# A change to a kernel

A Trainium2 kernel in raw Bass. Each change is traced through the code before it is run; then its result is given, and at the end why.

## The kernel

This version passes the check below.

~~~python
import concourse.bass as bass
from concourse import mybir
from contextlib import ExitStack
P = 128
F = 32
D = 32
C = 128
HALF = F // 2
ROT = HALF // 2
PAIRS = HALF * (HALF - 1) // 2
EXT = HALF + ROT
Q = P // D
BB = P // Q
UB = 8
UNITS = BB // UB
GB = 4
HJ = F // 4
BANK = 512
EMB_RING = 2
def build(nc, ids, tables, W0, W1, W_top1, b_top1, W_top2, b_top2, W_top3, dense, identity, out, scratch):
    fp32, i32 = mybir.dt.float32, mybir.dt.int32
    ALU, ACT = mybir.AluOpType, mybir.ActivationFunctionType
    B = ids.shape[0]
    TILES = B // P
    NX = dense.shape[1]
    H1, H2 = W_top1.shape[1], W_top2.shape[1]
    M1, M2 = H1 // P, H2 // P
    ctx = ExitStack()
    with ctx:
        def sb(name, shape, dt=fp32):
            return ctx.enter_context(nc.sbuf_tensor(name, shape, dt))
        def sem(name):
            return ctx.enter_context(nc.semaphore(name))
        def view(handle, offset, dims, part=None):
            whole = handle[tuple(slice(None) for _ in handle.shape)] if part is None else \
                handle[(slice(*part),) + tuple(slice(None) for _ in handle.shape[1:])]
            return bass.AP(whole.tensor, whole.offset + offset, [list(whole.ap[0])] + dims)
        idx = sb("idx", [P, TILES, F], i32)
        emb = sb("emb", [P, EMB_RING, F * D])
        ET = sb("ET", [P, 2, EXT, BB])
        z = sb("z", [P, 2, UB, 2 * PAIRS])
        z2 = sb("z2", [P, 2, UB, 2 * F])
        E = sb("E", [P, 2, UB, Q * F])
        tri = sb("tri", [P, 2, F, P])
        tsg = sb("tsg", [P, 2, HJ, P])
        V = sb("V", [P, 2, F, C])
        VS = sb("VS", [P, HJ, C])
        W0g = sb("W0g", [P, HJ, C])
        w0 = sb("w0", [P, F * F // P, C])
        w1 = sb("w1", [P, F, C])
        w0T = sb("w0T", [P, F * F])
        w0sym = sb("w0sym", [P, 2, HALF, EXT])
        w0pair = sb("w0pair", [P, 2, PAIRS])
        w0x = sb("w0x", [P, 2, HALF, HALF])
        corr1 = sb("corr1", [P, HALF, C])
        corr2 = sb("corr2", [P, HALF, C])
        corrS = sb("corrS", [P, HJ, C])
        ident = sb("ident", [P, P])
        dense_in = sb("dense_in", [P, TILES, NX])
        denseT = sb("denseT", [NX, B])
        wt1 = sb("wt1", [P, 2, H1])
        wt1d = sb("wt1d", [NX, H1])
        wt2 = sb("wt2", [P, M1, H2])
        wt3 = sb("wt3", [P, M2])
        bt1 = sb("bt1", [P, M1])
        bt2 = sb("bt2", [P, M2])
        x = sb("x", [P, 2, P])
        xd = sb("xd", [NX, P])
        h1 = sb("h1", [P, M1, P])
        h2 = sb("h2", [P, M2, P])
        yrow = sb("yrow", [1, B])
        cross = tri
        def bank(name):
            return ctx.enter_context(nc.psum_tensor(name, [P, BANK], fp32))
        pair_ps = [[bank(f"pair{s}_{c}") for c in range(2)] for s in range(2)]
        sg_ps = [bank(f"sg_{c}") for c in range(2)]
        acc_ps = bank("acc")
        hid_ps = bank("hid")
        setup_ps = [pair_ps[0][0], pair_ps[0][1], pair_ps[1][0], pair_ps[1][1], sg_ps[0], sg_ps[1]]
        ids_loaded = sem("ids_loaded")
        w0_loaded = sem("w0_loaded")
        ident_loaded = sem("ident_loaded")
        w1_loaded = [sem(f"w1_loaded{s}") for s in range(2)]
        small_loaded = sem("small_loaded")
        dense_loaded = sem("dense_loaded")
        gathered = [sem(f"gathered{i}") for i in range(EMB_RING)]
        setup_mm = sem("setup_mm")
        setup_act = sem("setup_act")
        setup_dve = sem("setup_dve")
        w0sym_ready = sem("w0sym_ready")
        w0prep_ready = sem("w0prep_ready")
        corrS_zero = sem("corrS_zero")
        E_zero = sem("E_zero")
        cross_stored = [sem(f"cross_stored{s}") for s in range(2)]
        corr_loaded = [sem(f"corr_loaded{s}") for s in range(2)]
        v_half = sem("v_half")
        vs_ready = sem("vs_ready")
        et_ready = sem("et_ready")
        z_ready = sem("z_ready")
        e_ready = sem("e_ready")
        t_formed = sem("t_formed")
        t_act = sem("t_act")
        t_dve = sem("t_dve")
        acc_ready = sem("acc_ready")
        x_ready = sem("x_ready")
        h1_mm = sem("h1_mm")
        h1_ready = sem("h1_ready")
        h2_mm = sem("h2_mm")
        h2_ready = sem("h2_ready")
        y_mm = sem("y_mm")
        y_ready = sem("y_ready")
        y_stored = sem("y_stored")
        N_W0T = F * F // BANK
        N_DENSE = N_W0T
        N_CROSS = N_DENSE + 1
        WPB = BANK // C
        CROSS_BANKS = 2 * 2 * HALF // WPB
        N_MAIN = N_CROSS + CROSS_BANKS
        N_SQ = N_MAIN + 2 * F // WPB
        N_SETUP = N_SQ + HJ // WPB
        def act_banks(n):
            return n // 2 + 1
        def dve_banks(n):
            return (n + 1) // 2
        def cross_bank(s, r, w):
            return N_CROSS + (s * 2 + r) * (HALF // WPB) + w
        SMALL = 7
        CORR_DMAS = 2 * ROT + 2
        block = ctx.enter_context(nc.Block())
        @block.sync
        def _(sp):
            sp.dma_start(idx[:, :, :], ids.rearrange("(t p) f -> p t f", p=P)).then_inc(ids_loaded, 16)
            sp.dma_start(w0[:, :, :], W0.rearrange("(t p) c -> p t c", p=P)).then_inc(w0_loaded, 16)
            sp.dma_start(ident[:, :], identity).then_inc(ident_loaded, 16)
            for s in range(2):
                sp.dma_start(w1[:, s * HALF:(s + 1) * HALF, :],
                             W1.rearrange("(h m) j -> m h j", m=C)[:, s * HALF:(s + 1) * HALF, :]).then_inc(w1_loaded[s], 16)
            for t in range(TILES):
                sp.dma_start(dense_in[:, t, :],
                             dense[t * P:(t + 1) * P, :].rearrange("(q b) n -> b q n", q=Q)).then_inc(dense_loaded, 16)
            for j in range(4):
                sp.dma_start(W0g[32 * j:32 * j + F, :, :],
                             W0.rearrange("(f j h) c -> j f h c", j=4, h=HJ)[j]).then_inc(small_loaded, 16)
            sp.dma_start(wt1[:, :, :], W_top1[0:2 * C, :].rearrange("(k p) n -> p k n", p=P)).then_inc(small_loaded, 16)
            sp.dma_start(wt1d[:, :], W_top1[2 * C:2 * C + NX, :]).then_inc(small_loaded, 16)
            sp.dma_start(wt2[:, :, :], W_top2.rearrange("(k p) n -> p k n", p=P)).then_inc(small_loaded, 16)
            sp.dma_start(wt3[:, :], W_top3).then_inc(small_loaded, 16)
            sp.dma_start(bt1[:, :], b_top1).then_inc(small_loaded, 16)
            sp.dma_start(bt2[:, :], b_top2).then_inc(small_loaded, 16)
            for s in range(2):
                for r in range(2):
                    sp.wait_ge(setup_act, act_banks(cross_bank(s, r, HALF // WPB - 1)))
                    sp.wait_ge(setup_dve, dve_banks(cross_bank(s, r, HALF // WPB - 1)))
                    rows = scratch[s][r * ROT:(r + 1) * ROT, :, :, :].rearrange("o t w j -> (o t) w j")
                    src = view(cross, (s * 2 + r) * HALF * C, [[C, HALF], [1, C]])
                    sp.dma_start(rows[:, 0:HALF, :], src).then_inc(cross_stored[s], 16)
                    sp.dma_start(rows[:, HALF:EXT, :], view(cross, (s * 2 + r) * HALF * C, [[C, ROT], [1, C]]))\
                      .then_inc(cross_stored[s], 16)
                    if r == 0:
                        again = scratch[s][HALF:EXT, :, :, :].rearrange("o t w j -> (o t) w j")
                        sp.dma_start(again[:, 0:HALF, :], src).then_inc(cross_stored[s], 16)
            so, st, sw = HALF * EXT * C, EXT * C, C
            for s in range(2):
                sp.wait_ge(cross_stored[s], 16 * 5)
                if s == 0:
                    sp.wait_ge(corrS_zero, 1)
                else:
                    sp.wait_ge(v_half, 2)
                whole = scratch[s][:, :, :, :]
                for k in range(1, ROT + 1):
                    n = HALF if k < ROT else ROT
                    part = (k - 1) * HALF
                    for dst, off in ((corr1, k * so), (corr2, k * sw)):
                        sp.dma_start(dst[part:part + n, :, :],
                                     bass.AP(whole.tensor, off, [[so + sw, n], [st, HALF], [1, C]]))\
                          .then_inc(corr_loaded[s], 16)
                for jj in range(2):
                    j = 2 * (1 - s) + jj
                    sp.dma_start(corrS[32 * j + s * HALF:32 * j + s * HALF + HALF, :, :],
                                 bass.AP(whole.tensor, jj * HJ * st, [[so + sw, HALF], [st, HJ], [1, C]]))\
                      .then_inc(corr_loaded[s], 16)
            sp.wait_ge(y_ready, TILES)
            sp.dma_start(out.rearrange("b o -> o b"), yrow[0:1, :]).then_inc(y_stored, 16)
            sp.wait_ge(y_stored, 16)
        @block.gpsimd
        def _(pool):
            pool.wait_ge(ids_loaded, 16)
            for t in range(TILES):
                if t >= EMB_RING:
                    pool.wait_ge(et_ready, t - EMB_RING + 1)
                for f in range(F):
                    pool.indirect_dma_start(
                        out=emb[:, t % EMB_RING, f * D:(f + 1) * D], out_offset=None, in_=tables[f][:, :],
                        in_offset=bass.IndirectOffsetOnAxis(ap=idx[:, t, f:f + 1], axis=0),
                    ).then_inc(gathered[t % EMB_RING], 16)
        @block.scalar
        def _(act):
            def setup_copy(n, dst, rows=P):
                act.wait_ge(setup_mm, n + 1)
                nc.scalar.copy(dst, setup_ps[n % 6][0:rows, :]).then_inc(setup_act, 1)
            def spread(u, ring, count):
                for q in range(Q):
                    lo, hi = q * D, (q + 1) * D
                    nc.scalar.copy(view(E, ring * UB * Q * F + q * F, [[Q * F, UB], [HALF, 2], [1, HALF]], (lo, hi)),
                                   view(ET, u * UB, [[1, UB], [EXT * BB, 2], [BB, HALF]], (lo, hi)))
                nc.scalar.copy(view(z2, ring * UB * 2 * F + F, [[2 * F, UB], [HALF, 2], [1, HALF]]),
                               view(ET, u * UB, [[1, UB], [EXT * BB, 2], [BB, HALF]])).then_inc(e_ready, 1)
            def empty(u, c, group):
                col = (u * UB + c * GB) * Q
                act.wait_ge(t_formed, group)
                nc.scalar.copy(view(tri, col, [[1, GB * Q], [P, F]], (0, PAIRS)),
                               view(pair_ps[0][c], 0, [[F, GB * Q], [1, F]], (0, PAIRS)))
                nc.scalar.copy(view(tsg, col, [[HJ * P, 2], [1, GB * Q], [P, HJ]]),
                               view(sg_ps[c], 0, [[GB * Q * HJ, 2], [HJ, GB * Q], [1, HJ]])).then_inc(t_act, 1)
            def mlp_input(t):
                act.wait_ge(acc_ready, t + 1)
                nc.scalar.copy(xd[:, :], denseT[:, bass.ts(t, P)])
                nc.scalar.copy(x[:, :, :], acc_ps[:, 0:2 * P].rearrange("p (k b) -> p k b", k=2)).then_inc(x_ready, 1)
            def mlp_hidden1(t):
                act.wait_ge(h1_mm, t + 1)
                for m in range(M1):
                    last = nc.scalar.activation(h1[:, m, :], hid_ps[:, m * P:(m + 1) * P], ACT.Relu, bias=bt1[:, m:m + 1])
                last.then_inc(h1_ready, 1)
            def mlp_hidden2(t):
                act.wait_ge(h2_mm, t + 1)
                for m in range(M2):
                    last = nc.scalar.activation(h2[:, m, :], acc_ps[:, (2 + m) * P:(3 + m) * P], ACT.Relu, bias=bt2[:, m:m + 1])
                last.then_inc(h2_ready, 1)
            def mlp_output(t):
                act.wait_ge(y_mm, t + 1)
                nc.scalar.copy(yrow[0:1, bass.ts(t, P)].rearrange("o (q b) -> o b q", q=Q),
                               hid_ps[0:1, 0:P].rearrange("o (b q) -> o b q", q=Q)).then_inc(y_ready, 1)
            def tile(t, first):
                act.wait_ge(et_ready, t + 1)
                for u in range(UNITS):
                    if not (first and u < 2):
                        act.wait_ge(t_formed, 2 * (t * UNITS + u) - 2)
                    spread(u, u % 2, None)
                    if not first:
                        if u == 1:
                            mlp_input(t - 1)
                        if u == 3:
                            mlp_hidden1(t - 1)
                    if u >= 1:
                        for c in range(2):
                            empty(u - 1, c, 2 * (t * UNITS + u - 1) + c + 1)
                if not first:
                    mlp_hidden2(t - 1)
                for c in range(2):
                    empty(UNITS - 1, c, 2 * (t * UNITS + UNITS - 1) + c + 1)
                if not first:
                    mlp_output(t - 1)
            setup_copy(0, w0T[:, 0:BANK])
            setup_copy(N_DENSE, denseT[:, :], NX)
            for n in range(N_CROSS, N_MAIN):
                if n % 2 == 0:
                    setup_copy(n, view(cross, (n - N_CROSS) * BANK, [[1, BANK]]))
            for n in range(N_MAIN, N_SQ):
                if n % 2 == 0:
                    setup_copy(n, view(V, (n - N_MAIN) * BANK, [[1, BANK]], (0, PAIRS)), PAIRS)
            for n in range(N_SQ, N_SETUP):
                if n % 2 == 0:
                    setup_copy(n, view(VS, (n - N_SQ) * BANK, [[1, BANK]]))
            act.wait_ge(E_zero, 1)
            for s in range(2):
                act.wait_ge(cross_stored[s], 16 * 5)
            act.wait_ge(small_loaded, 16 * (SMALL + 3))
            tile(0, True)
            with act.Fori(1, TILES) as t:
                tile(t, False)
            mlp_input(TILES - 1)
            mlp_hidden1(TILES - 1)
            mlp_hidden2(TILES - 1)
            mlp_output(TILES - 1)
        @block.vector
        def _(dve):
            def setup_copy(n, dst, rows=P):
                dve.wait_ge(setup_mm, n + 1)
                nc.vector.tensor_copy(dst, setup_ps[n % 6][0:rows, :]).then_inc(setup_dve, 1)
            def add_corrections(s):
                own = V[0:PAIRS, s, (1 - s) * HALF:(2 - s) * HALF, :]
                dve.wait_ge(corr_loaded[s], 16 * CORR_DMAS)
                for n, corr in enumerate((corr1, corr2)):
                    nc.vector.tensor_tensor(own, own, corr[0:PAIRS, :, :], ALU.add).then_inc(v_half, 1)
                    dve.wait_ge(v_half, 2 * s + n + 1)
            def transpose_tile(t, slot, gathers):
                dve.wait_ge(gathered[slot], gathers)
                for s in range(2):
                    nc.vector.transpose(view(ET, s * EXT * BB, [[1, HALF * BB]]), emb[:, slot, s * HALF * D:(s + 1) * HALF * D])
                    last = nc.vector.transpose(view(ET, (s * EXT + HALF) * BB, [[1, ROT * BB]]),
                                               emb[:, slot, s * HALF * D:(s * HALF + ROT) * D])
                last.then_inc(et_ready, 1)
                dve.wait_ge(et_ready, t + 1)
            def products(u, ring):
                o = u * UB
                for s in range(2):
                    nc.vector.tensor_tensor(
                        view(z, ring * UB * 2 * PAIRS + s * PAIRS, [[2 * PAIRS, UB], [HALF, ROT - 1], [1, HALF]]),
                        view(ET, s * EXT * BB + o, [[1, UB], [0, ROT - 1], [BB, HALF]]),
                        view(ET, s * EXT * BB + BB + o, [[1, UB], [BB, ROT - 1], [BB, HALF]]), ALU.mult)
                nc.vector.tensor_tensor(
                    view(z, ring * UB * 2 * PAIRS + HALF * (ROT - 1), [[2 * PAIRS, UB], [PAIRS, 2], [1, ROT]]),
                    view(ET, o, [[1, UB], [EXT * BB, 2], [BB, ROT]]),
                    view(ET, ROT * BB + o, [[1, UB], [EXT * BB, 2], [BB, ROT]]), ALU.mult)
                e = view(ET, o, [[1, UB], [EXT * BB, 2], [BB, HALF]])
                nc.vector.tensor_tensor(view(z2, ring * UB * 2 * F, [[2 * F, UB], [HALF, 2], [1, HALF]]),
                                        e, e, ALU.mult).then_inc(z_ready, 1)
            def empty(u, c, group):
                col = (u * UB + c * GB) * Q
                dve.wait_ge(t_formed, group)
                nc.vector.tensor_copy(view(tri, F * P + col, [[1, GB * Q], [P, F]], (0, PAIRS)),
                                      view(pair_ps[1][c], 0, [[F, GB * Q], [1, F]], (0, PAIRS))).then_inc(t_dve, 1)
            def tile(t, slot, gathers, first):
                if not first:
                    dve.wait_ge(e_ready, t * UNITS)
                transpose_tile(t, slot, gathers)
                for u in range(UNITS):
                    if not (first and u < 2):
                        dve.wait_ge(t_formed, 2 * (t * UNITS + u) - 2)
                    products(u, u % 2)
                    if u >= 1:
                        for c in range(2):
                            empty(u - 1, c, 2 * (t * UNITS + u - 1) + c + 1)
                for c in range(2):
                    empty(UNITS - 1, c, 2 * (t * UNITS + UNITS - 1) + c + 1)
            nc.vector.memset(E[:, :, :, :], 0.0).then_inc(E_zero, 1)
            nc.vector.memset(corrS[:, :, :], 0.0).then_inc(corrS_zero, 1)
            setup_copy(1, w0T[:, BANK:2 * BANK])
            dve.wait_ge(setup_act, 1)
            dve.wait_ge(setup_dve, 1)
            for s in range(2):
                o = s * HALF * (F + 1)
                nc.vector.tensor_tensor(w0x[:, s, :, :],
                                        view(w0T, s * HALF * F + (1 - s) * HALF, [[F, HALF], [1, HALF]]),
                                        view(w0T, (1 - s) * HALF * F + s * HALF, [[1, HALF], [F, HALF]]), ALU.add)
                for q0, q1 in ((0, HALF), (HALF, EXT)):
                    n = q1 - q0
                    last = nc.vector.tensor_tensor(w0sym[:, s, :, q0:q1], view(w0T, o, [[F, HALF], [1, n]]),
                                                   view(w0T, o, [[1, HALF], [F, n]]), ALU.add)
            last.then_inc(w0sym_ready, 1)
            dve.wait_ge(w0sym_ready, 1)
            for s in range(2):
                nc.vector.tensor_copy(view(w0pair, s * PAIRS, [[HALF, ROT - 1], [1, HALF]]),
                                      view(w0sym, s * HALF * EXT + 1, [[1, ROT - 1], [EXT + 1, HALF]]))
                last = nc.vector.tensor_copy(view(w0pair, s * PAIRS + HALF * (ROT - 1), [[1, ROT]]),
                                             view(w0sym, s * HALF * EXT + ROT, [[EXT + 1, ROT]]))
            last.then_inc(w0prep_ready, 1)
            for n in range(N_CROSS, N_MAIN):
                if n % 2 == 1:
                    setup_copy(n, view(cross, (n - N_CROSS) * BANK, [[1, BANK]]))
            for n in range(N_MAIN, N_SQ):
                if n % 2 == 1:
                    setup_copy(n, view(V, (n - N_MAIN) * BANK, [[1, BANK]], (0, PAIRS)), PAIRS)
            for n in range(N_SQ, N_SETUP):
                if n % 2 == 1:
                    setup_copy(n, view(VS, (n - N_SQ) * BANK, [[1, BANK]]))
            dve.wait_ge(setup_act, act_banks(N_SETUP - 1))
            dve.wait_ge(setup_dve, dve_banks(N_SETUP - 1))
            for s in range(2):
                dve.wait_ge(cross_stored[s], 16 * 5)
            add_corrections(0)
            tile(0, 0, 16 * F, True)
            add_corrections(1)
            nc.vector.tensor_tensor(VS[:, :, :], VS[:, :, :], corrS[:, :, :], ALU.add).then_inc(vs_ready, 1)
            tile(1, 1, 16 * F, False)
            with dve.Fori(1, TILES // EMB_RING) as i:
                for slot in range(EMB_RING):
                    tile(i * EMB_RING + slot, slot, (i + 1) * (16 * F), False)
        @block.tensor
        def _(pe):
            def setup_bank(n):
                if n >= 6:
                    if n % 2 == 0:
                        pe.wait_ge(setup_act, act_banks(n - 6))
                    else:
                        pe.wait_ge(setup_dve, dve_banks(n - 6))
                return setup_ps[n % 6]
            def form(u, t, first):
                ring = u % 2
                pe.wait_ge(z_ready, t * UNITS + u + 1)
                pe.wait_ge(e_ready, t * UNITS + u + 1)
                for c in range(2):
                    if not (first and u == 0):
                        pe.wait_ge(t_act, 2 * (t * UNITS + u) + c - 1)
                        pe.wait_ge(t_dve, 2 * (t * UNITS + u) + c - 1)
                    for b in range(GB):
                        bb = c * GB + b
                        for s in range(2):
                            nc.tensor.matmul(pair_ps[s][c][0:PAIRS, b * Q * F:(b + 1) * Q * F],
                                             z[:, ring, bb, s * PAIRS:(s + 1) * PAIRS], E[:, ring, bb, :],
                                             start=True, stop=True)
                    for b in range(GB):
                        bb = c * GB + b
                        for g in range(2):
                            for j in range(4):
                                o = (g * GB + b) * Q * HJ
                                last = nc.tensor.matmul(
                                    sg_ps[c][32 * j:32 * j + F, o:o + Q * HJ], z2[:, ring, bb, g * F:(g + 1) * F],
                                    view(E, (ring * UB + bb) * Q * F + j * HJ, [[F, Q], [1, HJ]]), start=True, stop=True)
                    last.then_inc(t_formed, 1)
            def contract(t, wait_v, between):
                pe.wait_ge(t_act, 2 * UNITS * (t + 1))
                pe.wait_ge(t_dve, 2 * UNITS * (t + 1))
                if wait_v:
                    pe.wait_ge(v_half, 2)
                for s in range(2):
                    if wait_v and s == 1:
                        pe.wait_ge(v_half, 4)
                    for h in range(F):
                        nc.tensor.matmul(acc_ps[:, P:2 * P], V[0:PAIRS, s, h, :], tri[0:PAIRS, s, h, :],
                                         start=(s == 0 and h == 0), stop=False)
                    if s == 0 and between:
                        between()
                if wait_v:
                    pe.wait_ge(vs_ready, 1)
                for h in range(HJ):
                    nc.tensor.matmul(acc_ps[:, P:2 * P], VS[:, h, :], tsg[:, 0, h, :], start=False, stop=(h == HJ - 1))
                for h in range(HJ):
                    last = nc.tensor.matmul(acc_ps[:, 0:P], W0g[:, h, :], tsg[:, 1, h, :], start=(h == 0), stop=(h == HJ - 1))
                last.then_inc(acc_ready, 1)
            def mlp1(t):
                pe.wait_ge(x_ready, t + 1)
                for m in range(M1):
                    o = hid_ps[:, m * P:(m + 1) * P]
                    for k in range(2):
                        nc.tensor.matmul(o, wt1[:, k, m * P:(m + 1) * P], x[:, k, :], start=(k == 0), stop=False)
                    last = nc.tensor.matmul(o, wt1d[:, m * P:(m + 1) * P], xd[:, :], start=False, stop=True)
                last.then_inc(h1_mm, 1)
            def mlp2(t):
                pe.wait_ge(h1_ready, t + 1)
                for m in range(M2):
                    for k in range(M1):
                        last = nc.tensor.matmul(acc_ps[:, (2 + m) * P:(3 + m) * P], wt2[:, k, m * P:(m + 1) * P],
                                                h1[:, k, :], start=(k == 0), stop=(k == M1 - 1))
                last.then_inc(h2_mm, 1)
            def mlp3(t):
                pe.wait_ge(h2_ready, t + 1)
                for k in range(M2):
                    last = nc.tensor.matmul(hid_ps[0:1, 0:P], wt3[:, k:k + 1], h2[:, k, :], start=(k == 0), stop=(k == M2 - 1))
                last.then_inc(y_mm, 1)
            pe.wait_ge(ident_loaded, 16)
            pe.wait_ge(w0_loaded, 16)
            for n in range(N_W0T):
                for i in range(BANK // P):
                    last = nc.tensor.transpose(setup_ps[n][:, i * P:(i + 1) * P], w0[:, n * (BANK // P) + i, :], ident[:, :])
                last.then_inc(setup_mm, 1)
            pe.wait_ge(dense_loaded, 16 * TILES)
            for t in range(TILES):
                last = nc.tensor.transpose(setup_ps[N_DENSE][0:NX, t * P:(t + 1) * P], dense_in[:, t, :], ident[:, :])
            last.then_inc(setup_mm, 1)
            pe.wait_ge(w0prep_ready, 1)
            for s in range(2):
                pe.wait_ge(w1_loaded[s], 16)
                for r in range(2):
                    for w in range(HALF // WPB):
                        n = cross_bank(s, r, w)
                        nc.tensor.matmul(setup_bank(n)[:, :], w0x[:, s, r * ROT:(r + 1) * ROT, :].rearrange("m o t -> m (o t)"),
                                         w1[:, s * HALF + w * WPB:s * HALF + (w + 1) * WPB, :].rearrange("m w j -> m (w j)"),
                                         start=True, stop=True).then_inc(setup_mm, 1)
            for s in range(2):
                for h in range(F // WPB):
                    n = N_MAIN + s * (F // WPB) + h
                    nc.tensor.matmul(setup_bank(n)[0:PAIRS, :], w0pair[:, s, :],
                                     w1[:, h * WPB:(h + 1) * WPB, :].rearrange("m w j -> m (w j)"),
                                     start=True, stop=True).then_inc(setup_mm, 1)
            for i in range(HJ // WPB):
                ps = setup_bank(N_SQ + i)
                for j in range(4):
                    h = j * HJ + i * WPB
                    last = nc.tensor.matmul(ps[32 * j:32 * j + F, :], w0T[:, 0:F * F:F + 1],
                                            w1[:, h:h + WPB, :].rearrange("m w j -> m (w j)"), start=True, stop=True)
                last.then_inc(setup_mm, 1)
            pe.wait_ge(setup_act, act_banks(N_SETUP - 1))
            pe.wait_ge(setup_dve, dve_banks(N_SETUP - 1))
            pe.wait_ge(small_loaded, 16 * (SMALL + 3))
            for u in range(UNITS):
                form(u, 0, True)
            contract(0, True, None)
            with pe.Fori(1, TILES) as t:
                form(0, t, False)
                form(1, t, False)
                mlp1(t - 1)
                form(2, t, False)
                form(3, t, False)
                mlp2(t - 1)
                contract(t, False, lambda: mlp3(t - 1))
            mlp1(TILES - 1)
            mlp2(TILES - 1)
            mlp3(TILES - 1)
def kernel(**inputs):
    import numpy as np
    import concourse.bacc as bacc
    from concourse.bass_utils import run_bass_kernel_spmd
    nc = bacc.Bacc("TRN2", target_bir_lowering=False, num_devices=1)
    arrays = {}
    def given(name, array):
        array = np.ascontiguousarray(array)
        arrays[name] = array
        return nc.dram_tensor(name, array.shape, mybir.dt.from_np(array.dtype), kind="ExternalInput").ap()
    ids = given("ids_in", inputs["ids"])
    tables = [given(f"tbl_{f}_in", inputs[f"tbl_{f}"]) for f in range(F)]
    by_partition = {name: np.asarray(inputs[name]).reshape(-1, P).T for name in ("b_top1", "b_top2", "W_top3")}
    args = [given(name + "_in", by_partition.get(name, inputs[name])) for name in
            ("L0_rec_W0", "L0_rec_W1", "W_top1", "b_top1", "W_top2", "b_top2", "W_top3", "dense_ctx")]
    identity = given("identity_in", np.eye(P, dtype=np.float32))
    out = nc.dram_tensor("out_y", (ids.shape[0], 1), mybir.dt.float32, kind="ExternalOutput").ap()
    scratch = [nc.dram_tensor(f"cross_scratch{s}", (EXT, HALF, EXT, C), mybir.dt.float32, kind="Internal").ap()
               for s in range(2)]
    build(nc, ids, tables, *args, identity, out, scratch)
    result = run_bass_kernel_spmd(nc, [arrays], core_ids=[0])
    return result.results[0]["out_y"]
~~~

## The check

Each version is built for the chip and then run in the instruction-level simulator with its race detector on. The run must end, and the outputs must be finite and agree with the reference within bounds. A version can fail by a data race, a semaphore race, a deadlock, NaN or inf, wrong values, a read of memory that it has not written, or a refusal by the build. The simulator fills memory that was never written with NaN and refuses most reads of bytes that still belong to an earlier tile.

## Change 1, to the kernel above

~~~diff
--- before.py
+++ after.py
@@ -15,6 +15,7 @@
 UNITS = BB // UB
 GB = 4
 HJ = F // 4
+H_OF_BLOCK = [0, HALF, HJ, HALF + HJ]
 BANK = 512
 EMB_RING = 2
 def build(nc, ids, tables, W0, W1, W_top1, b_top1, W_top2, b_top2, W_top3, dense, identity, out, scratch):
@@ -77,10 +78,13 @@
         acc_ps = bank("acc")
         hid_ps = bank("hid")
         setup_ps = [pair_ps[0][0], pair_ps[0][1], pair_ps[1][0], pair_ps[1][1], sg_ps[0], sg_ps[1]]
+        def sg_copy(g, part, c, col):
+            return (view(tsg, g * HJ * P + col, [[1, GB * Q], [P, HJ]], (64 * part, 64 * part + 64)),
+                    view(sg_ps[c], part * HJ, [[HALF, GB * Q], [1, HJ]], (64 * g, 64 * g + 64)))
         ids_loaded = sem("ids_loaded")
         w0_loaded = sem("w0_loaded")
         ident_loaded = sem("ident_loaded")
-        w1_loaded = [sem(f"w1_loaded{s}") for s in range(2)]
+        w1_loaded = [sem(f"w1_loaded{n}") for n in range(F * C // BANK)]
         small_loaded = sem("small_loaded")
         dense_loaded = sem("dense_loaded")
         gathered = [sem(f"gathered{i}") for i in range(EMB_RING)]
@@ -132,15 +136,15 @@
             sp.dma_start(idx[:, :, :], ids.rearrange("(t p) f -> p t f", p=P)).then_inc(ids_loaded, 16)
             sp.dma_start(w0[:, :, :], W0.rearrange("(t p) c -> p t c", p=P)).then_inc(w0_loaded, 16)
             sp.dma_start(ident[:, :], identity).then_inc(ident_loaded, 16)
-            for s in range(2):
-                sp.dma_start(w1[:, s * HALF:(s + 1) * HALF, :],
-                             W1.rearrange("(h m) j -> m h j", m=C)[:, s * HALF:(s + 1) * HALF, :]).then_inc(w1_loaded[s], 16)
+            for n in range(2 * HALF // WPB):
+                sp.dma_start(w1[:, n * WPB:(n + 1) * WPB, :],
+                             W1.rearrange("(h m) j -> m h j", m=C)[:, n * WPB:(n + 1) * WPB, :]).then_inc(w1_loaded[n], 16)
             for t in range(TILES):
                 sp.dma_start(dense_in[:, t, :],
                              dense[t * P:(t + 1) * P, :].rearrange("(q b) n -> b q n", q=Q)).then_inc(dense_loaded, 16)
-            for j in range(4):
+            for j, h in enumerate(H_OF_BLOCK):
                 sp.dma_start(W0g[32 * j:32 * j + F, :, :],
-                             W0.rearrange("(f j h) c -> j f h c", j=4, h=HJ)[j]).then_inc(small_loaded, 16)
+                             W0.rearrange("(f h) c -> f h c", h=F)[:, h:h + HJ, :]).then_inc(small_loaded, 16)
             sp.dma_start(wt1[:, :, :], W_top1[0:2 * C, :].rearrange("(k p) n -> p k n", p=P)).then_inc(small_loaded, 16)
             sp.dma_start(wt1d[:, :], W_top1[2 * C:2 * C + NX, :]).then_inc(small_loaded, 16)
             sp.dma_start(wt2[:, :, :], W_top2.rearrange("(k p) n -> p k n", p=P)).then_inc(small_loaded, 16)
@@ -175,7 +179,7 @@
                                      bass.AP(whole.tensor, off, [[so + sw, n], [st, HALF], [1, C]]))\
                           .then_inc(corr_loaded[s], 16)
                 for jj in range(2):
-                    j = 2 * (1 - s) + jj
+                    j = 2 * jj + 1 - s
                     sp.dma_start(corrS[32 * j + s * HALF:32 * j + s * HALF + HALF, :, :],
                                  bass.AP(whole.tensor, jj * HJ * st, [[so + sw, HALF], [st, HJ], [1, C]]))\
                       .then_inc(corr_loaded[s], 16)
@@ -208,10 +212,10 @@
             def empty(u, c, group):
                 col = (u * UB + c * GB) * Q
                 act.wait_ge(t_formed, group)
+                for part in range(2):
+                    nc.scalar.copy(*sg_copy(0, part, c, col))
                 nc.scalar.copy(view(tri, col, [[1, GB * Q], [P, F]], (0, PAIRS)),
-                               view(pair_ps[0][c], 0, [[F, GB * Q], [1, F]], (0, PAIRS)))
-                nc.scalar.copy(view(tsg, col, [[HJ * P, 2], [1, GB * Q], [P, HJ]]),
-                               view(sg_ps[c], 0, [[GB * Q * HJ, 2], [HJ, GB * Q], [1, HJ]])).then_inc(t_act, 1)
+                               view(pair_ps[0][c], 0, [[F, GB * Q], [1, F]], (0, PAIRS))).then_inc(t_act, 1)
             def mlp_input(t):
                 act.wait_ge(acc_ready, t + 1)
                 nc.scalar.copy(xd[:, :], denseT[:, bass.ts(t, P)])
@@ -244,11 +248,10 @@
                     if u >= 1:
                         for c in range(2):
                             empty(u - 1, c, 2 * (t * UNITS + u - 1) + c + 1)
-                if not first:
-                    mlp_hidden2(t - 1)
                 for c in range(2):
                     empty(UNITS - 1, c, 2 * (t * UNITS + UNITS - 1) + c + 1)
                 if not first:
+                    mlp_hidden2(t - 1)
                     mlp_output(t - 1)
             setup_copy(0, w0T[:, 0:BANK])
             setup_copy(N_DENSE, denseT[:, :], NX)
@@ -308,6 +311,8 @@
             def empty(u, c, group):
                 col = (u * UB + c * GB) * Q
                 dve.wait_ge(t_formed, group)
+                for part in range(2):
+                    nc.vector.tensor_copy(*sg_copy(1, part, c, col))
                 nc.vector.tensor_copy(view(tri, F * P + col, [[1, GB * Q], [P, F]], (0, PAIRS)),
                                       view(pair_ps[1][c], 0, [[F, GB * Q], [1, F]], (0, PAIRS))).then_inc(t_dve, 1)
             def tile(t, slot, gathers, first):
@@ -318,6 +323,8 @@
                     if not (first and u < 2):
                         dve.wait_ge(t_formed, 2 * (t * UNITS + u) - 2)
                     products(u, u % 2)
+                    if first and u == 3:
+                        add_corrections(0)
                     if u >= 1:
                         for c in range(2):
                             empty(u - 1, c, 2 * (t * UNITS + u - 1) + c + 1)
@@ -358,7 +365,6 @@
             dve.wait_ge(setup_dve, dve_banks(N_SETUP - 1))
             for s in range(2):
                 dve.wait_ge(cross_stored[s], 16 * 5)
-            add_corrections(0)
             tile(0, 0, 16 * F, True)
             add_corrections(1)
             nc.vector.tensor_tensor(VS[:, :, :], VS[:, :, :], corrS[:, :, :], ALU.add).then_inc(vs_ready, 1)
@@ -392,11 +398,12 @@
                     for b in range(GB):
                         bb = c * GB + b
                         for g in range(2):
-                            for j in range(4):
-                                o = (g * GB + b) * Q * HJ
+                            for half in range(2):
+                                row = 32 * (2 * g + half)
                                 last = nc.tensor.matmul(
-                                    sg_ps[c][32 * j:32 * j + F, o:o + Q * HJ], z2[:, ring, bb, g * F:(g + 1) * F],
-                                    view(E, (ring * UB + bb) * Q * F + j * HJ, [[F, Q], [1, HJ]]), start=True, stop=True)
+                                    sg_ps[c][row:row + F, b * Q * HALF:(b + 1) * Q * HALF], z2[:, ring, bb, g * F:(g + 1) * F],
+                                    view(E, (ring * UB + bb) * Q * F + half * HALF, [[F, Q], [1, HALF]]),
+                                    start=True, stop=True)
                     last.then_inc(t_formed, 1)
             def contract(t, wait_v, between):
                 pe.wait_ge(t_act, 2 * UNITS * (t + 1))
@@ -450,10 +457,11 @@
             last.then_inc(setup_mm, 1)
             pe.wait_ge(w0prep_ready, 1)
             for s in range(2):
-                pe.wait_ge(w1_loaded[s], 16)
                 for r in range(2):
                     for w in range(HALF // WPB):
                         n = cross_bank(s, r, w)
+                        if r == 0:
+                            pe.wait_ge(w1_loaded[s * (HALF // WPB) + w], 16)
                         nc.tensor.matmul(setup_bank(n)[:, :], w0x[:, s, r * ROT:(r + 1) * ROT, :].rearrange("m o t -> m (o t)"),
                                          w1[:, s * HALF + w * WPB:s * HALF + (w + 1) * WPB, :].rearrange("m w j -> m (w j)"),
                                          start=True, stop=True).then_inc(setup_mm, 1)
@@ -466,7 +474,7 @@
             for i in range(HJ // WPB):
                 ps = setup_bank(N_SQ + i)
                 for j in range(4):
-                    h = j * HJ + i * WPB
+                    h = H_OF_BLOCK[j] + i * WPB
                     last = nc.tensor.matmul(ps[32 * j:32 * j + F, :], w0T[:, 0:F * F:F + 1],
                                             w1[:, h:h + WPB, :].rearrange("m w j -> m (w j)"), start=True, stop=True)
                 last.then_inc(setup_mm, 1)
~~~

### Trace

1. The hunks, in order.
- `H_OF_BLOCK = [0, 16, 8, 24]`: new order of the h blocks.
- `sg_copy`: views of `tsg` (64 partitions from `64*part`) and `sg_ps[c]` (64 partitions from `64*g`).
- `w1_loaded` becomes `F*C//BANK` = 8 semaphores.
- SP: 8 `w1` loads; `W0g` loaded by `H_OF_BLOCK`.
- SP: `corrS` block index `j = 2*jj + 1 - s`.
- ACT `empty`: two `sg_copy(0, ...)` copies first, `t_act` moves to the `tri` copy.
- ACT `tile`: `mlp_hidden2` moves behind the last two `empty` calls.
- DVE `empty`: two new `sg_copy(1, ...)` copies out of `sg_ps[c]`.
- DVE: `add_corrections(0)` moves into tile 0 at `u == 3`.
- PE `form`: new layout of `sg_ps[c]`.
- PE setup: one `w1_loaded` wait per chunk; `VS` matmuls use `H_OF_BLOCK`.

2. PE layout of `sg_ps[c]`. `row = 32*(2g+half)` gives 0, 32 for g=0 and 64, 96 for g=1. Columns are `b*64:(b+1)*64`, b up to 3, so 256 columns, inside the bank. lhsT is [128, 32]; rhs `[[F,Q],[1,HALF]]` has 64 elements from `half*16`. So partition `64g+32half+f`, column `b*64+q*16+hh` holds h = `16*half+hh`. Each matmul is start and stop, so cleared bits harm nothing. All start at SBUF partition 0, one row tile; outputs start at 0/32/64/96.

3. `sg_copy` values. Source: partitions `64g..64g+63`, offset `part*8`, dims `[[16,16],[1,8]]`; last column 8+240+7 = 255, all written. Destination partition `64part+32half+f`, block j = `2part+half`, h = `16half+8part+hh`. j=0→0, j=1→16, j=2→8, j=3→24, equal to `H_OF_BLOCK`. Destination offset `g*1024 + col + i + 128*hh`; last col = (24+4)*4 = 112, +15 = 127, so inside `tsg[:, g]`. Both parts fill all 128 partitions.

4. Consumers of that order. `W0g` block j takes `W0[(f h)]` with h from `H_OF_BLOCK[j]`, shape [32, 8, 128]; still 4 DMAs, and 4+6 = 10 = `SMALL + 3`. `VS` uses `w1[:, h:h+4]` at `H_OF_BLOCK[j] + 4i`, at most 31. `corrS` formerly held h = `16(1-s) + 8jj` in block `2(1-s)+jj`; the new block has half = 1-s, part = jj, so j = `2jj+1-s`. The line matches for all four (s, jj).

5. Do ACT and DVE collide in `sg_ps[c]`? Both wait only on `t_formed >= group` and then read the same bank unordered. ACT calls `sg_copy(0, ...)`: partitions 0–63, quadrants 0 and 1. DVE calls `sg_copy(1, ...)`: partitions 64–127, quadrants 2 and 3. The Trainium skill, "PSUM — Partial Sum Buffer", states that a collision is per bank and quadrant, and that engine pairs on different quadrants of one bank were measured clean. The `(64*g, 64*g+64)` slice separates them. Their writes go to `tsg[:, 0]` and `tsg[:, 1]`, disjoint bytes.

6. Are the partition-shifted copies legal? ACT part 1 reads 0–63 and writes 64–127; DVE part 0 reads 64–127 and writes 0–63. Each operand takes its partitions from dim 0 of `handle[64:128]` or `handle[0:64]`, 64 channels on each side, fp32, one PSUM input. The Trainium skill, "VectorE: DVE Perf Modes", models input and output start quadrants separately and gives the equal-start refusal only for SBUF inputs of two-input instructions; a copy has one input, so the hang form is not met either. For ScalarE the Trainium skill does not say whether such a shift is refused; this stays a residual build risk.

7. Reuse of `sg_ps[c]` by PE. `form` waits `t_act` and `t_dve >= 2*(4t+u)+c-1`; for t=0, u=1, c=0 that is 1, the emptying of group 1, same bank. The increments sit on the `tri` copy, the last instruction of `empty`; the sg copies stand before it on the same engine, whose queue is strict FIFO by the PSUM page. These are independent accesses, no same-engine read-after-write. `contract` waits for both at `8(t+1)` before reading `tsg`, which now covers DVE's `tsg[:, 1]`. Counts stay two per unit.

8. DVE overwriting `tsg[:, 1]` while `contract(t)` reads it? DVE's first `empty` of tile t+1 waits `t_formed >= 8(t+1)+1`, raised by a matmul in `form(0, t+1)`, issued after all of `contract(t)`; matmuls complete in program order. Setup use of `sg_ps` is over: DVE waited `setup_act` and `setup_dve` for `N_SETUP-1`.

9. `mlp_hidden2` moved: a cycle? PE order: `form(3,t)`, `mlp2(t-1)` (needs `h1_ready`, given at u=3 before any wait on later groups), `contract(t)` needs `t_act >= 8(t+1)`. ACT now gives this after `t_formed` of `form(3)`, with no wait on `h2_mm` first. Then `mlp_hidden2` waits `h2_mm >= t`, already due. PE waits `h2_ready` in `between()`, then raises `y_mm`. No cycle.

10. `mlp_hidden2` against `acc_ps`: this is the lost ordering. Before, ACT's reads of `acc_ps[:, (2+m)*P:(3+m)*P]` preceded the `empty(UNITS-1, ...)` that brings `t_act` to `8(t+1)`, so `pe.wait_ge(t_act, 2*UNITS*(t+1))` kept `contract` out of the bank until the reads ended. Now, for t=1: `t_act` reaches 16, then ACT runs `mlp_hidden2(0)` reading columns 256 and up, all 128 partitions. PE passes both waits at 16 and issues 32 matmuls into `acc_ps[:, P:2*P]`, all 128 partitions, same bank `acc`. The only wait on `h2_ready` is in `mlp3`, after the whole s=0 loop. So TensorE writes and ScalarE reads the same bank and quadrants with nothing between them. By step 5's rule, disjoint columns still collide. Both sides are released by the same event, so real overlap is likely. The same holds at t=2 and t=3 (`denseT` copy of one bank gives B = 512, TILES = 4). The epilogue `mlp_hidden2(3)` has no `contract` beside it.

11. `add_corrections(0)` at u=3 of tile 0. It waits `corr_loaded[0] >= 16*18`; SP needs only `cross_stored[0]` and `corrS_zero`, neither from later DVE work. SP's s=1 overwrite of `corr1`, `corr2` still waits `v_half >= 2`; PE waits the same before reading `V`. `z_ready` 4 is raised before the stall, and `add_corrections(1)` follows tile 0. The `V` copies were waited for earlier. Closed by `sp.wait_ge(v_half, 2)`.

12. `w1_loaded`. `2*16//4` = 8 loads, 8 semaphores, one DMA each. The cross matmul (s, r=0, w) reads chunk `4s+w` and waits on index `4s+w`. After s=1, r=0 all eight have been waited for, ahead of the main and `VS` matmuls. Six more semaphores leave the total near 41.

13. Weighing. Layout, counts and liveness close. A refusal of the shifted 64-partition copies would come first but no printed line or stated rule shows it. The unordered pair of step 10 exists on every schedule from t=1: ACT's activation reads of `acc_ps` against the s=0 matmuls of `contract`. It is expected to be reported as a PSUM bank conflict; a pass would need the detector to judge by bytes only, since the columns differ.

Verdict before the run: it fails with a data race (chance of passing: 24 in 100).

### Result

The version failed with a data race.

~~~text
PsumBankConflict: PSUM bank conflict (core 0): Activation READ(acc) and the earlier PE WRITE(acc) both use PSUM bank 6, partitions 0-31, and nothing orders them: the earlier instruction is PE instruction #546 and engine Activation is only synchronized with PE instructions through #536.
Prior Instruction I-1757 :  PE Matmult out=[dt.float32@acc_set+128:[[512, 128], [1, 128]]] in=[dt.float32@tri_set+1152:[[8192, 120], [1, 128]], dt.float32@V_set+1152:[[8192, 120], [1, 128]]] start_tensor_calc=False stop_tensor_calc=False tile_size=(128, 128) tile_position=(0, 0) 
Current Instruction I-747 : ACT Activation wait:S[h2_mm]>=R[Activation_Activation___fori_626_i_snap_629] out=[dt.float32@h2_set:[[256, 128], [1, 128]]] in=[dt.float32@acc_set+256:[[512, 128], [1, 128]], dt.float32@bt2_set:[[2, 128], [1, 1]], 1, 0] func=ActivationFunctionType.Relu 
~~~

## Trying a fix

Step 10 found this. In bank 6, `acc_set+256` is the m=0 read of `mlp_hidden2`; `acc_set+128` with `V_set+1152` is the s=0, h=9 matmul of `contract`, PE #546. Activation is synchronized only through #536. `contract` must wait for that read; waiting there keeps the early empties.

~~~diff
--- before.py
+++ after.py
@@ -409,4 +409,6 @@
                 pe.wait_ge(t_act, 2 * UNITS * (t + 1))
                 pe.wait_ge(t_dve, 2 * UNITS * (t + 1))
+                if between:
+                    pe.wait_ge(h2_ready, t)
                 if wait_v:
                     pe.wait_ge(v_half, 2)
~~~

`h2_ready` reaches t on the last activation of `mlp_hidden2(t-1)`, so every read of `acc_ps` precedes the first `contract(t)` matmul. No cycle arises: that activation needs `h2_mm >= t`, raised by `mlp2(t-1)` before `contract(t)`, and the last empties need only formed groups. Tile 0 has no `between`, so it skips the wait. The remaining risk is a hidden fault in the new layout or the later corrections; the trace's arithmetic for both holds. Chance of passing: 91 in 100.

The patched version passed the check.

The run confirms that the wait on `h2_ready` in `contract` orders the pair and that no deadlock or second fault shows in the simulator; it was not run on a chip. The patch cures the fault and keeps the move of `mlp_hidden2`. The s=0 matmuls no longer overlap that layer's activations. "`contract` must wait for that read" holds while both use bank `acc`; moving `mlp_hidden2` back ahead of the last empties would supply the order through `t_act`.

## Why change 1 failed

The Trainium skill, "PSUM — Partial Sum Buffer", gives the rule: two engines on one bank and quadrant collide even at disjoint columns, with status 1004 and mostly wrong reads. A chip would be exposed to this whenever the two accesses overlap in time (not run). Before the change, the place of `mlp_hidden2(t - 1)` ahead of the last two `empty` calls let the `t_act` wait in `contract` cover its reads.

The trace in hindsight. Step 10 decided it, by listing the ordering lost with the move of `mlp_hidden2`. The semaphore total that step 12 puts near 41 counts to 43 in the printed code, which decides nothing. Step 6 left open whether the partition-shifted ScalarE copies would be refused: the build accepted them, and the patched version keeps them along with the shared reads of `sg_ps[c]` from step 5. That their values are right was shown in the simulator only. The doubt in step 13 is settled: for two engines in PSUM the checker judges by bank and partitions, not by bytes. Step 10 inferred `TILES = 4` from the `denseT` copy, as no shapes are printed.

To carry over. When a PSUM access is moved behind a semaphore increment on its engine, list the waits of other engines that this increment meets. Check whether the instructions they release touch the same bank and quadrant, whatever the columns, and whether another wait still orders the pair.
